# Start-up order of the mixing-matrix setup, split constant and router loads, and two chunks of token normalisation moved to GpSimd

A Trainium2 kernel in raw Bass, reviewed for correctness before it was run.

## The reference

~~~python
import numpy as np
import jax
import jax.numpy as jnp
def _softmax(x, axis=-1):
    return jax.nn.softmax(x, axis=axis)
def _gelu(x):
    return jax.nn.gelu(x, approximate=True)
def _silu(x):
    return jax.nn.silu(x)
def _sigmoid(x):
    return jax.nn.sigmoid(x)
def _layernorm(x, axis=-1, eps=1e-05):
    m = jnp.mean(x, axis=axis, keepdims=True)
    v = jnp.var(x, axis=axis, keepdims=True)
    return (x - m) / jnp.sqrt(v + eps)
def _scatter_add(tgt, idx, src, axis=0):
    return tgt.at[idx].add(src)
def _segment_sum(src, seg, n):
    return jax.ops.segment_sum(src, seg, n)
kernel_name = 'mk_metaformer_d1_conv_nchw512_r4_369be5'
def setup_inputs(seed: int=0):
    np.random.seed(seed)
    _w = jnp.asarray
    def _rec_inputs():
        import jax
        import jax.numpy as jnp
        _gk = jax.random.key(seed)
        x = -0.000125 + 0.9999 * jax.random.normal(jax.random.fold_in(_gk, 1), (16, 128, 16, 16), jnp.float32)
        return x
    x = _rec_inputs()
    def _L0_conv_setup():
        import jax, jax.numpy as jnp
        import numpy as np
        EPS = 1e-08
        def _compute_W(V, C, eps=EPS):
            W = jnp.eye(C, dtype=V.dtype)
            def step(W, v):
                v = v / (jnp.linalg.norm(v) + eps)
                W = W - 2.0 * jnp.outer(v, v @ W)
                return (W, None)
            W, _ = jax.lax.scan(step, W, V)
            return W
        key = jax.random.key(seed)
        k1, k2 = jax.random.split(key)
        x = jax.random.normal(k1, (16, 128, 16, 16), dtype=jnp.float32)
        V = jax.random.normal(k2, (32, 128), dtype=jnp.float32)
        return {'x': x, 'V': V}
    _L0_conv_all = _L0_conv_setup()
    _L0_conv_in = {k: v for k, v in _L0_conv_all.items() if k in ('V',)}
    del _L0_conv_all
    def _L0_ffn_setup():
        import jax, jax.numpy as jnp
        import numpy as np
        NUM_EXPERTS = 32
        GROUP_SIZE = 4
        NUM_GROUPS = NUM_EXPERTS // GROUP_SIZE
        C_CAP = 1.0
        key = jax.random.key(seed)
        ks = jax.random.split(key, 5)
        B, S, H = (16, 512, 128)
        D_FF = int(H * 4 * (2.0 / 3.0))
        x = jax.random.normal(ks[0], (B, S, H), dtype=jnp.float32)
        W_router = jax.random.normal(ks[1], (H, NUM_EXPERTS), dtype=jnp.float32) * (1.0 / np.sqrt(H))
        b_router = jnp.zeros((NUM_EXPERTS,), dtype=jnp.float32)
        W_up = jax.random.normal(ks[2], (NUM_GROUPS, H, D_FF), dtype=jnp.float32) * (1.0 / np.sqrt(H))
        b_up = jnp.zeros((NUM_GROUPS, D_FF), dtype=jnp.float32)
        W_down = jax.random.normal(ks[3], (NUM_EXPERTS, D_FF, H), dtype=jnp.float32) * (1.0 / np.sqrt(D_FF))
        b_down = jnp.zeros((NUM_EXPERTS, H), dtype=jnp.float32)
        return {'x': x, 'W_router': W_router, 'b_router': b_router, 'W_up': W_up, 'b_up': b_up, 'W_down': W_down, 'b_down': b_down}
    _L0_ffn_all = _L0_ffn_setup()
    _L0_ffn_in = {k: v for k, v in _L0_ffn_all.items() if k in ('W_router', 'b_router', 'W_up', 'b_up', 'W_down', 'b_down')}
    del _L0_ffn_all
    return {'x': x, 'L0_conv_V': _L0_conv_in['V'], 'L0_ffn_W_router': _L0_ffn_in['W_router'], 'L0_ffn_b_router': _L0_ffn_in['b_router'], 'L0_ffn_W_up': _L0_ffn_in['W_up'], 'L0_ffn_b_up': _L0_ffn_in['b_up'], 'L0_ffn_W_down': _L0_ffn_in['W_down'], 'L0_ffn_b_down': _L0_ffn_in['b_down']}
def reference(x, L0_conv_V, L0_ffn_W_router, L0_ffn_b_router, L0_ffn_W_up, L0_ffn_b_up, L0_ffn_W_down, L0_ffn_b_down):
    import jax
    import jax.numpy as jnp
    def _L0_conv_ref(x, V):
        import jax, jax.numpy as jnp
        import numpy as np
        EPS = 1e-08
        def _compute_W(V, C, eps=EPS):
            W = jnp.eye(C, dtype=V.dtype)
            def step(W, v):
                v = v / (jnp.linalg.norm(v) + eps)
                W = W - 2.0 * jnp.outer(v, v @ W)
                return (W, None)
            W, _ = jax.lax.scan(step, W, V)
            return W
        B, C, H, Wd = x.shape
        W = _compute_W(V, C)
        return jnp.einsum('oc,bchw->bohw', W, x)
    def _L0_ffn_ref(x, W_router, b_router, W_up, b_up, W_down, b_down):
        import jax, jax.numpy as jnp
        import numpy as np
        NUM_EXPERTS = 32
        GROUP_SIZE = 4
        NUM_GROUPS = NUM_EXPERTS // GROUP_SIZE
        C_CAP = 1.0
        B, S, H = x.shape
        bs = B * S
        E = NUM_EXPERTS
        k = min(int(bs * C_CAP) // E, bs)
        xf = x.reshape(bs, H)
        h = xf @ W_router + b_router
        Sm = jax.nn.softmax(h, axis=-1)
        G_ek, idx_ek = jax.lax.top_k(Sm.T, k)
        tokens = xf[idx_ek]
        D_FF = W_up.shape[-1]
        tok_g = tokens.reshape(NUM_GROUPS, GROUP_SIZE, k, H)
        up = jnp.einsum('gjkh,ghf->gjkf', tok_g, W_up) + b_up[:, None, None, :]
        act = jax.nn.silu(up).reshape(E, k, D_FF)
        Eout = jnp.einsum('ekf,efh->ekh', act, W_down) + b_down[:, None, :]
        weighted = G_ek[..., None] * Eout
        y = jnp.zeros((bs, H), dtype=x.dtype).at[idx_ek.reshape(-1)].add(weighted.reshape(-1, H))
        return y.reshape(B, S, H)
    def _gn(v, G=32, eps=1e-05):
        B_, C_, H_, W_ = v.shape
        g = v.reshape(B_, G, C_ // G, H_, W_)
        m = jnp.mean(g, axis=(2, 3, 4), keepdims=True)
        s = jnp.var(g, axis=(2, 3, 4), keepdims=True)
        return ((g - m) / jnp.sqrt(s + eps)).reshape(v.shape)
    def _ln_c(v, eps=1e-06):
        m = jnp.mean(v, axis=1, keepdims=True)
        s = jnp.var(v, axis=1, keepdims=True)
        return (v - m) / jnp.sqrt(s + eps)
    def _ln_t(v, eps=1e-05):
        m = jnp.mean(v, axis=-1, keepdims=True)
        s = jnp.var(v, axis=-1, keepdims=True)
        return (v - m) / jnp.sqrt(s + eps)
    def _to_tokens(v):
        B_, C_, H_, W_ = v.shape
        return v.reshape(B_, C_, H_ * W_).transpose(0, 2, 1)
    def _from_tokens(t, like):
        B_, C_, H_, W_ = like.shape
        return t.transpose(0, 2, 1).reshape(B_, C_, H_, W_)
    x = x + _L0_conv_ref(_ln_c(x), L0_conv_V)
    t = _to_tokens(x)
    t = t + _L0_ffn_ref(_ln_t(t), L0_ffn_W_router, L0_ffn_b_router, L0_ffn_W_up, L0_ffn_b_up, L0_ffn_W_down, L0_ffn_b_down)
    x = _from_tokens(t, x)
    return x
_drawn_inputs = setup_inputs
def setup_inputs(seed=0):
    import zlib
    import numpy as np
    out = dict(_drawn_inputs(seed))
    spreads = {'L0_ffn_b_router': (0.0, 0.8), 'L0_ffn_b_up': (0.0, 0.8), 'L0_ffn_b_down': (0.0, 0.765)}
    factors = {}
    for name, (base, spread) in spreads.items():
        noise = np.random.default_rng([zlib.crc32(name.encode()), seed]).standard_normal(out[name].shape)
        drawn = base * np.exp(spread * noise) if base else spread * noise
        out[name] = jnp.asarray(drawn.astype(out[name].dtype))
    for name, factor in factors.items():
        out[name] = (out[name] * factor).astype(out[name].dtype)
    return out
~~~

## The kernel before

This version passed the check below.

Parts that the change does not touch are left out, as marked.

~~~python
import numpy as np
from contextlib import ExitStack
import concourse.bass as bass
from concourse import mybir
IMAGES, C, SIDE = 16, 128, 16
PIX = SIDE * SIDE
TOK = IMAGES * PIX
E = 32
K = TOK // E
GROUPS = 8
PER = E // GROUPS
DFF = 341
HH = 32
P = 128
CH = TOK // 512
TPC = 4
TILES = TOK // P
ROW = C + E
FF = [(0, 128), (128, 128), (256, DFF - 256)]
FR = DFF - 256
LEVELS = HH.bit_length() - 1
FLOOR = 2.0 ** -102
FULL_EXP_ROUNDS, FULL_MAN_ROUNDS = 7, 23
QUARTERS = P // E
BLOCKS = 4
CANDS = 8 * QUARTERS * BLOCKS
DEPTH = 32
LIFT = 33 / 32
# ... lines 29 to 41 left out
XAHEAD = 4
XSLOTS = (3, 2, 2, 2, 1, 1, 1, 1, 1)
ACT_STATS = (2, 3, 4, 5, 6)
DVE_STATS = tuple(g for g in range(CH) if g not in ACT_STATS)
LATE_STATS = 4
SCALE_LAG = 3
KEYS_LAG = 6
FIRST_FINDS = 8
ON_PE = 6
SCATTERED = E - ON_PE
HOTS = 3
INTO = tuple((SCATTERED - 1 - e) % 2 for e in range(SCATTERED))
AHEAD = E
UNIT_SIZES = (2, 2, 4, 4, 4, 4, 4, 4, 4)
UNITS = tuple((sum(UNIT_SIZES[:k]), n) for k, n in enumerate(UNIT_SIZES))
UNIT_OF = tuple(k for k, n in enumerate(UNIT_SIZES) for _ in range(n))
# ... lines 58 to 92 left out
def metaformer_block(nc, x, V, w_router, b_router, w_up, b_up, w_down, b_down, c32, c16, ch16, ccol, out):
    f32, f16, bf16, i32 = mybir.dt.float32, mybir.dt.float16, mybir.dt.bfloat16, mybir.dt.int32
    ALU, ACT, AX = mybir.AluOpType, mybir.ActivationFunctionType, mybir.AxisListType
    rows = nc.dram_tensor("token_rows", (TOK, ROW), f32, kind="Internal").ap()
    acc = [nc.dram_tensor(f"acc{i}", (TOK, C), f32, kind="Internal").ap() for i in range(2)]
    ctx = ExitStack()
    with ctx:
        def sb(name, shape, dt=f32):
            return ctx.enter_context(nc.sbuf_tensor(name, shape, dt))
        def pb(name, shape, dt=f32):
            return ctx.enter_context(nc.psum_tensor(name, shape, dt))
        def sem(name):
            return ctx.enter_context(nc.semaphore(name))
        k32 = sb("k32", [P, C32_COLS])
        k16 = sb("k16", [P, C16_COLS], f16)
        kh16 = sb("kh16", [P, CH16_COLS], f16)
        def c_(name, n=P):
            return k32[0:n, slice(*C32[name])]
        ident, centre = c_("ident"), c_("centre")
# ... lines 112 to 119 left out
        X = sb("X", [P, CH, 512])
# ... lines 121 to 155 left out
        S = sb("S", [P, TILES, E])
# ... lines 157 to 210 left out
        pr = act[:, 1, :, :].rearrange("p j n -> p (j n)")[:, 0:CH * P].rearrange("p (g u e) -> p g u e", g=CH, u=TPC)
        y0, y1, ysum, yo = x1, xf, x1, X
        columns = wide16[:, :, :].rearrange("p i n -> p (i n)")
        def hot(k):
            w = wdn[:, (k % HOTS) * 8:(k % HOTS + 1) * 8, :, :]
            return w.rearrange("p e j c -> p (e j c)").bitcast(bf16)
        rest = key[:, :, :].rearrange("p g n -> p (g n)")[:, 0:ON_PE * C].rearrange("p (k c) -> p k c", k=ON_PE)
        S16 = S[:, :, :].rearrange("p t e -> p (t e)").bitcast(bf16)
        parts = [S16[:, 0:ON_PE * C], S16[:, CH * P:CH * P + ON_PE * C], zero[:, :].bitcast(bf16)[:, 0:ON_PE * C]]
        parts = [t.rearrange("p (k c) -> p k c", k=ON_PE) for t in parts]
        PZ = pb("PZ", [P, 4, 512])
        PT = pb("PT", [P, 2, 512])
        PM = pb("PM", [P, 2, 512])
        s_const = sem("constants_loaded")
        s_const16 = sem("counting_constants_loaded")
        s_v = sem("v_loaded")
        s_router = sem("router_loaded")
        s_x = [sem(f"x_loaded{g}") for g in range(CH)]
        s_wup = sem("w_up_loaded")
        s_wdn = sem("w_down_loaded")
        s_bup = sem("b_up_loaded")
        s_zero = sem("zero_ready")
        s_set = sem("w_setup_pe")
        s_setv = sem("w_setup_dve")
        s_vc = sem("v_products_ready")
        s_seta = sem("w_setup_act")
        s_fill = sem("fills_ready")
        s_wst = sem("stage_w_ready")
        s_wones = sem("warm_one_ready")
        s_top8 = sem("top8_ready")
        s_top8t = sem("top8_transposed")
        s_top8ts = sem("top8_transposed_in_sbuf")
# ... lines 243 to 265 left out
        dch = sem("dve_chain")
        ach = sem("act_chain")
        pch = sem("pool_chain")
        s_xt = sem("x_transposed")
        s_xts = sem("x_transposed_in_sbuf")
        s_z = sem("mixed_ready")
        s_st1 = sem("channel_stats_ready")
        s_rs1 = sem("channel_rstd_ready")
        s_x1 = sem("residual_ready")
        s_st2 = sem("token_stats_ready")
        s_sta = sem("channel_square_sums_ready")
        s_xf = sem("normalised_ready")
        s_zfree = sem("mixed_used")
        s_lg = sem("logits_ready")
        s_exp = sem("exp_ready")
        s_S = sem("softmax_ready")
        s_sT = sem("softmax_transposed")
        s_key = sem("keys_ready")
        s_rows_x = sem("rows_x_stored")
        s_rows_s = sem("rows_s_stored")
        s_acc0 = sem("acc0_filled")
        s_acc1 = sem("acc1_filled")
        s_sum = sem("count_sums_ready")
        s_tie = sem("tie_totals_ready")
        s_tieb = sem("tie_bases_ready")
# ... lines 291 to 298 left out
        s_idx = sem("indices_ready")
        s_g = [sem(f"gathered{k}") for k in range(len(UNITS))]
        s_gT = sem("gathered_transposed")
        s_gTs = sem("gathered_transposed_in_sbuf")
# ... lines 303 to 320 left out
        acc_v = [a.rearrange("(p g u) c -> g p u c", g=CH, u=TPC) for a in acc]
        def out_bank(g):
            return (PZ[:, 0, :], PZ[:, 1, :], PT[:, 0, :], PT[:, 1, :], PM[:, 0, :], PM[:, 1, :], PZ[:, 2, :], PZ[:, 3, :])[g]
        def down_bank(e):
            return (PZ[:, 2, 0:C], PZ[:, 3, 0:C], PM[:, 1, 0:C])[e % 3]
        def b4(t):
            return t.unsqueeze(2).to_broadcast([P, TPC, E])
        def per_chunk(t, g):
            return t[:, g * TPC:(g + 1) * TPC, :]
        @block.sync
        def _(sp):
            sp.dma_start(v_raw[:, :], V).then_inc(s_v, 16)
            sp.dma_start(k32[:, :], c32).then_inc(s_const, 16)
            for g in range(CH):
                sp.dma_start(X[:, g, :].rearrange("p (u n) -> p u n", u=TPC), x_v[g // 2, g % 2]).then_inc(s_x[g], 16)
            sp.dma_start(k16[:, :], c16).then_inc(s_const16, 16)
            sp.dma_start(kh16[:, :], ch16).then_inc(s_const16, 16)
            sp.dma_start(wup[:, :, :], w_up.rearrange("g c f -> c g f")).then_inc(s_wup, 16)
            for j, (f0, fn) in enumerate(FF):
                sp.dma_start(bup[0:fn, j, :], b_up[f0:f0 + fn, :]).then_inc(s_bup, 16)
            for j in range(2):
                sp.dma_start(wdn[:, :, j, :], w_down[:, j * P:(j + 1) * P, :].rearrange("e f c -> f e c")).then_inc(s_wdn, 16)
            sp.dma_start(wdn2[0:FR, :, :], w_down[:, 2 * P:DFF, :].rearrange("e f c -> f e c")).then_inc(s_wdn, 16)
            sp.dma_start(wdn2[FR:FR + 1, :, :], b_down.rearrange("(o e) c -> o e c", o=1)).then_inc(s_wdn, 16)
            sp.wait_ge(s_zero, 1)
            for q in range(4):
                sp.dma_start(acc[1][q * 1024:(q + 1) * 1024, :].rearrange("(p k) c -> p (k c)", p=P), zero[:, :]).then_inc(s_acc1, 16)
            for g in range(CH + 2):
                if g < CH:
                    sp.wait_ge(s_x1, TPC * (g + 1))
                    sp.dma_start(acc_v[0][g], per_chunk(x1, g)).then_inc(s_acc0, 16)
                if g >= 2:
                    sp.wait_ge(s_S, g - 1)
                    sp.dma_start(rows_v[g - 2, :, :, C:ROW], per_chunk(S, g - 2)).then_inc(s_rows_s, 16)
            for g in range(CH):
                sp.wait_ge(s_xf, g + 1)
                sp.dma_start(rows_v[g, :, :, 0:C], per_chunk(xf, g)).then_inc(s_rows_x, 16)
            sp.wait_ge(s_idx, 1)
            sp.dma_start(columns, ccol.to_broadcast([P, TOK])).then_inc(s_col, 16)
            sp.wait_ge(s_sc[0], 16 * INTO.count(0))
            for g in range(CH):
                sp.dma_start(per_chunk(y0, g), acc_v[0][g]).then_inc(s_y[g], 16)
            for g in range(CH):
                sp.wait_ge(s_yo, g + 1)
                sp.dma_start(out_v[g // 2, g % 2], yo[:, g, :].rearrange("p (u n) -> p u n", u=TPC)).then_inc(s_out, 16)
            sp.wait_ge(s_out, 16 * CH)
        @block.gpsimd
        def _(pool):
            nch = [0]
            def link(ins):
                nch[0] += 1
                ins.then_inc(pch, 1)
                pool.wait_ge(pch, nch[0])
            link(nc.gpsimd.memset(mhalf[:, :], -0.5))
            nc.gpsimd.memset(zero[:, :], 0.0).then_inc(s_zero, 1)
            pool.wait_ge(s_const16, 32)
            nc.gpsimd.tensor_scalar(same_guess[:, :], same_expert, LIFT / (QUARTERS * BLOCKS), None, ALU.mult).then_inc(s_same, 1)
            def channel_rstd(g):
                if g in ACT_STATS:
                    pool.wait_ge(s_sta, ACT_STATS.index(g) + 1)
                    link(nc.gpsimd.tensor_scalar(ve1[:, g, :], sq_sum1[:, g, :], 1.0 / C, 1e-6, ALU.mult, ALU.add))
                else:
                    pool.wait_ge(s_st1, TPC * (DVE_STATS.index(g) + 1))
                    link(nc.gpsimd.tensor_scalar(ve1[:, g, :], mv1[:, g, :, 1], 1e-6, None, ALU.add))
                nc.gpsimd.tensor_tensor(rs1[:, g, :], ve1[:, g, :], mhalf[:, :], ALU.pow).then_inc(s_rs1, 1)
            for g in range(XAHEAD):
                channel_rstd(g)
            for g in range(CH + SCALE_LAG):
                if g < CH:
                    pool.wait_ge(s_st2, g + 1)
                    link(nc.gpsimd.tensor_tensor(rs2[:, g, :], ve2[:, g, :], mhalf[:, :], ALU.pow))
                    pool.wait_ge(s_zfree, g + 1)
                    L = lg[:, g, :, :]
                    link(nc.gpsimd.tensor_tensor(L, L, b4(rs2[:, g, :]), ALU.mult))
                    if g == 0:
                        pool.wait_ge(s_router, 32)
                    nc.gpsimd.tensor_tensor(L, L, router_b[:, :].unsqueeze(1).to_broadcast([P, TPC, E]), ALU.subtract).then_inc(s_bias, 1)
                if 2 <= g < 2 + CH - XAHEAD:
                    channel_rstd(XAHEAD - 2 + g)
                if g >= SCALE_LAG:
                    h = g - SCALE_LAG
                    pool.wait_ge(s_smr, h + 1)
                    nc.gpsimd.tensor_tensor(per_chunk(S, h), pr[:, h, :, :], b4(rsm[:, h, :]), ALU.mult).then_inc(s_S, 1)
            pool.wait_ge(s_S, CH)
            nc.gpsimd.memset(act[64:P, :, 2, :], 1.0).then_inc(s_fill, 1)
            def gather(e):
                pool.wait_ge(s_idx, e + 1)
                nc.gpsimd.indirect_dma_start(
                    out=xg[:, e, :], out_offset=None, in_=rows[:, :],
                    in_offset=bass.IndirectOffsetOnAxis(ap=idx[:, e:e + 1], axis=0)).then_inc(s_g[UNIT_OF[e]], 16)
            def scatter(e):
                pool.wait_ge(s_eo, e + 1)
                i = INTO[e]
                if e >= 2:
                    pool.wait_ge(s_sc[i], 16 * INTO[:e].count(i))
                nc.gpsimd.indirect_dma_start(
                    out=acc[i][:, :], out_offset=bass.IndirectOffsetOnAxis(ap=idx[:, e:e + 1], axis=0),
                    in_=eo[:, e, :], in_offset=None, compute_op=ALU.add).then_inc(s_sc[i], 16)
            pool.wait_ge(s_rows_x, 16 * CH)
            pool.wait_ge(s_rows_s, 16 * CH)
            pool.wait_ge(s_acc0, 16 * CH)
            pool.wait_ge(s_acc1, 16 * 4)
            for e in range(AHEAD):
                gather(e)
# ... lines 425 to 429 left out
                e += 1
            while e < SCATTERED:
                scatter(e)
                e += 1
        @block.scalar
        def _(a):
            nch = [0]
            def link(ins):
                nch[0] += 1
                ins.then_inc(ach, 1)
                a.wait_ge(ach, nch[0])
            a.dma_start(router[:, :], w_router).then_inc(s_router, 16)
            a.dma_start(router_b[:, :], b_router.rearrange("(o e) -> o e", o=1).to_broadcast([P, E])).then_inc(s_router, 16)
            a.wait_ge(s_wones, 1)
            nc.scalar.activation(warm[:, 1:2], warm[:, 0:1], ACT.Sqrt)
            a.wait_ge(s_vsq, 1)
            nc.scalar.activation(v_norm[:, 1:2], v_norm[:, 0:1], ACT.Sqrt).then_inc(s_seta, 1)
            def copy_x(g):
                a.wait_ge(s_xt, g + 1)
                if g in ACT_STATS:
                    for u in range(TPC):
                        ins = nc.scalar.activation(xT[:, g, u, :], PT[:, g % 2, u * P:(u + 1) * P], ACT.Copy,
                                                   accum_out=sum1[:, g, u:u + 1])
                    ins.then_inc(s_xts, 1)
                    a.wait_ge(s_xts, g + 1)
                    link(nc.scalar.activation(neg_mean1[:, g, :], sum1[:, g, :], ACT.Copy, scale=-1.0 / C))
                    for u in range(TPC):
                        ins = nc.scalar.activation(xf[:, g * TPC + u, :], xT[:, g, u, :], ACT.Square, bias=neg_mean1[:, g, u:u + 1],
                                                   accum_out=sq_sum1[:, g, u:u + 1])
                    ins.then_inc(s_sta, 1)
                else:
                    nc.scalar.activation(xT[:, g, :, :], PT[:, g % 2, :].rearrange("p (u c) -> p u c", u=TPC), ACT.Copy).then_inc(s_xts, 1)
            def exps(g):
# ... lines 463 to 485 left out
            while done < CH:
                keys(done)
                done += 1
            def normalise(g):
                for u in range(TPC):
                    t = g * TPC + u
                    ins = nc.scalar.activation(xf[:, t, :], x1[:, t, :], ACT.Identity, bias=shift2[:, g, u:u + 1], scale=rs2[:, g, u:u + 1])
                ins.then_inc(s_xf, 1)
            a.wait_ge(s_shift, 1)
            normalise(0)
            a.wait_ge(s_high, 1)
            with nc.allow_low_precision(reason="a sum of at most CH * P signs is exact in float16"):
                nc.scalar.activation(junk_a[:, :], keys2, ACT.Sign, bias=high[:, 0:1], scale=-1.0, accum_out=cnt_a[:, 0:1]).then_inc(s_cnta, 1)
            for g in range(1, CH - 1):
                normalise(g)
            a.wait_ge(s_selp, 2)
            nc.scalar.activation(selT[:, 1, :], PT[:, 1, :], ACT.Copy).then_inc(s_selp2, 1)
            normalise(CH - 1)
            a.wait_ge(s_base, 2)
            for g in range(GROUPS // 2, GROUPS):
                nc.scalar.activation(cum[:, g, 0:P], PZ[:, 1, (g - GROUPS // 2) * P:(g - GROUPS // 2 + 1) * P], ACT.Identity,
                                     bias=base[:, g:g + 1]).then_inc(s_cuma, 1)
            nc.scalar.activation(warm[:, 1:2], warm[:, 0:1], ACT.Silu)
            for k, (e0, n) in enumerate(UNITS):
                a.wait_ge(s_gT, k + 1)
                if k >= 2:
                    a.wait_ge(s_up, 3 * (k - 1))
                nc.scalar.activation(xgT[:, k % 2, 0:n * P], PT[:, 0, 0:n * P], ACT.Copy).then_inc(s_gTs, 1)
                if k == 0:
                    a.wait_ge(s_bup, 48)
                    a.wait_ge(s_fill, 1)
                for j, (f0, fn) in enumerate(FF):
                    a.wait_ge(s_up, 3 * k + j + 1)
                    if k >= 2 and j == 0:
                        a.wait_ge(s_dn, UNITS[k - 1][0])
                    src = PT[0:fn, 1, 0:n * P] if (3 * k + j) % 2 == 0 else PM[0:fn, 0, 0:n * P]
                    nc.scalar.activation(act[0:fn, k % 2, j, 0:n * P], src, ACT.Silu, bias=bup[0:fn, j, e0 // PER:e0 // PER + 1]).then_inc(s_act, 1)
            a.wait_ge(s_rows_x, 16 * CH)
            a.wait_ge(s_sc[1], 16 * INTO.count(1))
            for g in range(CH):
                a.dma_start(per_chunk(y1, g), acc_v[1][g]).then_inc(s_y[g], 16)
            for g in range(CH):
                a.wait_ge(s_yT, g + 1)
                nc.scalar.activation(yo[:, g, :], out_bank(g), ACT.Copy).then_inc(s_yo, 1)
        @block.vector
        def _(v):
            nch = [0]
            def link(ins):
                nch[0] += 1
                ins.then_inc(dch, 1)
# ... lines 536 to 543 left out
                for _ in range(n):
                    join_stats1()
                    g, u = DVE_STATS[tiles[0] // TPC], tiles[0] % TPC
                    if u == 0:
                        v.wait_ge(s_xts, g + 1)
                    nc.vector.bn_stats(bn1[:, g, u, :], xT[:, g, u, :]).then_inc(dch, 1)
                    nch[0] += 1
                    waiting.append((g, u, nch[0]))
                    tiles[0] += 1
            nc.vector.memset(warm[:, 0:1], 1.0).then_inc(s_wones, 1)
            v.wait_ge(s_v, 16)
            nc.vector.scalar_tensor_tensor(v_sq[:, :], v_raw[:, :], 1.0, v_raw[:, :], ALU.mult, ALU.mult, accum_out=v_norm[:, 0:1]).then_inc(s_vsq, 1)
            v.wait_ge(s_const, 16)
            nc.vector.tensor_copy(cb[:, 0:C], centre)
            v.wait_ge(s_set, 1)
            nc.vector.tensor_scalar(cb[:, C:C + E], PM[:, 1, 0:E], -1.0, None, ALU.mult)
            nc.vector.tensor_scalar(stage_w[:, C + E:C + 2 * E], PM[:, 1, 0:E], -1.0, None, ALU.mult).then_inc(s_setv, 1)
            v.wait_ge(s_seta, 1)
            link(nc.vector.tensor_scalar(v_norm[:, 1:2], v_norm[:, 1:2], 1e-8, None, ALU.add))
            link(nc.vector.reciprocal(v_norm[:, 2:3], v_norm[:, 1:2]))
            nc.vector.tensor_scalar(v_vb[:, 0:C], v_raw[:, :], v_norm[:, 2:3], None, ALU.mult).then_inc(s_setv, 1)
            v.wait_ge(s_set, 2)
            nc.vector.tensor_copy(v_t[:, :], PM[:, 0, 0:HH]).then_inc(s_setv, 1)
            v.wait_ge(s_set, 3)
            nc.vector.tensor_tensor(gm[:, :, :], PM[0:HH, 1, 0:HH].unsqueeze(1).to_broadcast([HH, LEVELS, HH]),
                                    c_("merge", HH).rearrange("p (l h) -> p l h", l=LEVELS), ALU.mult)
            link(nc.vector.tensor_tensor(g0[:, :], PM[0:HH, 1, 0:HH], c_("merge0", HH), ALU.mult))
            nc.vector.scalar_tensor_tensor(Tt[:, :], gm[:, 0, :], -4.0, c_("two_eye", HH), ALU.mult, ALU.add)
            nc.vector.scalar_tensor_tensor(Tm[:, :], g0[:, :], -4.0, c_("two_eye", HH), ALU.mult, ALU.add).then_inc(s_setv, 1)
            v.wait_ge(s_set, 4)
            nc.vector.tensor_copy(v_c[:, :], PZ[0:HH, 0, 0:C])
            nc.vector.tensor_copy(v_vb[:, C:C + E], PZ[0:HH, 0, C:C + E]).then_inc(s_vc, 1)
            for l in range(1, LEVELS):
                if l > 2:
                    stats1()
                v.wait_ge(s_set, 3 + 2 * l)
                nc.vector.tensor_copy(Am[:, :], PM[0:HH, 0, 0:HH]).then_inc(s_setv, 1)
                if l > 1:
                    stats1()
                v.wait_ge(s_set, 4 + 2 * l)
                nc.vector.tensor_tensor(Tm[:, :], Tm[:, :], PM[0:HH, 1, 0:HH], ALU.subtract)
                nc.vector.tensor_tensor(Tt[:, :], Tt[:, :], PM[0:HH, 1, HH:2 * HH], ALU.subtract).then_inc(s_setv, 1)
            n = 2 + 2 * LEVELS
            stats1(1)
            v.wait_ge(s_set, n + 1)
            nc.vector.tensor_copy(t_vb[:, :], PM[0:HH, 0, 0:C + E]).then_inc(s_setv, 1)
            stats1(2)
            join_stats1()
            v.wait_ge(s_set, n + 2)
            nc.vector.tensor_tensor(stage_w[:, 0:C + E], cb[:, :], PM[:, 1, 0:C + E], ALU.subtract).then_inc(s_wst, 1)
            def zview(g, lo, n):
                return PZ[:, 2 * (g % 2):2 * (g % 2) + 2, 0:2 * (C + 2 * E)].rearrange("p k (w c) -> p k w c", w=2)[:, :, :, lo:lo + n]
            def residual(g):
                v.wait_ge(s_rs1, g + 1)
                for u in range(TPC):
                    if u % 2 == 0:
                        v.wait_ge(s_z, 2 * g + u // 2 + 1)
                    z = PZ[:, 2 * (g % 2) + u // 2, (u % 2) * (C + 2 * E):(u % 2) * (C + 2 * E) + C]
                    nc.vector.scalar_tensor_tensor(x1[:, g * TPC + u, :], z, rs1[:, g, u:u + 1], xT[:, g, u, :],
                                                   ALU.mult, ALU.add).then_inc(s_x1, 1)
            def stats2(g):
                v.wait_ge(s_x1, TPC * (g + 1))
                for u in range(TPC):
                    ins = nc.vector.bn_stats(bn2[:, g, u, :], x1[:, g * TPC + u, :])
                nch[0] += 1
                ins.then_inc(dch, 1)
                return nch[0]
            def aggregate(g, at):
                v.wait_ge(dch, at)
                for u in range(TPC):
                    ins = nc.vector.bn_aggr(mv2[:, g, u, :], bn2[:, g, u, :])
                nch[0] += 1
                ins.then_inc(dch, 1)
                return nch[0]
            def for_rstd(g, at):
                v.wait_ge(dch, at)
                nc.vector.tensor_scalar(ve2[:, g, :], mv2[:, g, :, 1], 1e-5, None, ALU.add).then_inc(s_st2, 1)
            def b22(t):
                return t.rearrange("p (k w) -> p k w", k=2).unsqueeze(3).to_broadcast([P, 2, 2, E])
            def logits(g):
                L22 = lg[:, g, :, :].rearrange("p (k w) e -> p k w e", k=2)
                nc.vector.tensor_tensor(L22, zview(g, C, E), b22(rs1[:, g, :]), ALU.mult).then_inc(dch, 1)
                nch[0] += 1
                return nch[0]
# ... lines 628 to 639 left out
            def leading(b):
                v.wait_ge(s_key, (b + 1) * CH // BLOCKS)
                link(nc.vector.max(lead[:, b, :], block(keys2, b)))
                nc.vector.tensor_copy(eighth[:, b:b + 1], lead[:, b, 7:8]).then_inc(s_lead, 1)
            for g in range(CH + SCALE_LAG):
# ... lines 645 to 658 left out
                if g == CH + 1:
                    nc.vector.scalar_tensor_tensor(shift2[:, :, :], mv2[:, :, :, 0], -1.0, rs2[:, :, :], ALU.mult, ALU.mult).then_inc(s_shift, 1)
                    leading(0)
                if g == CH + 2:
# ... lines 663 to 670 left out
            for b in range(BLOCKS):
                nc.vector.scalar_tensor_tensor(block(upto, b), block(keys2, b), high[:, 0:1], block(keys2, b), ALU.is_le, ALU.mult).then_inc(dch, 1)
                nch[0] += 1
            for b in range(BLOCKS):
                v.wait_ge(dch, nch[0] - BLOCKS + 1 + b)
                nc.vector.max(top8[:, b, :], block(upto, b)).then_inc(s_top8, 1)
            v.wait_ge(s_top8t, 1)
            nc.vector.tensor_copy(top8t[:, :], PT[0:8 * BLOCKS, 0, 0:P]).then_inc(s_top8ts, 1)
            v.wait_ge(s_cands, 1)
            link(nc.vector.tensor_copy(cands[:, 0, :], PT[0:E, 1, 0:CANDS]))
# ... lines 681 to 696 left out
            nc.vector.tensor_copy(thr_row[:, :].rearrange("p (u e) -> p u e", u=QUARTERS),
                                  PT[0:1, 0, 0:E].unsqueeze(1).to_broadcast([1, QUARTERS, E])).then_inc(s_thrrow, 1)
            v.wait_ge(s_nmissed, 1)
            nc.vector.tensor_copy(flag[:, :], PM[0:1, 1, 0:1]).then_inc(s_flag, 1)
# ... lines 701 to 744 left out
            link(nc.vector.tensor_copy(tot[:, :], PZ[:, 0:2, :].rearrange("p k (g n) -> p (k g) n", n=P)[:, :, P - 1]))
            nc.vector.tensor_copy(cum[:, :, P:P + 1], c_("tile_start").unsqueeze(1).to_broadcast([P, GROUPS, 1])).then_inc(s_tot, 1)
            v.wait_ge(s_base, 1)
            ins = nc.vector.tensor_copy(base[:, :], PM[:, 1, 0:GROUPS])
# ... lines 749 to 753 left out
            def one_hot(g):
                link(nc.vector.tensor_scalar(after[:, g, :], slots16, base[:, g:g + 1], None, ALU.is_ge))
                nc.vector.scalar_tensor_tensor(onehot[:, g, :], slots16, bend[:, g:g + 1], after[:, g, :], ALU.is_lt, ALU.mult).then_inc(s_oh, 1)
            def token_number(e):
                v.wait_ge(s_find, e + 1)
                link(nc.vector.tensor_scalar(junk2[:, :], PZ[:, e % 2, 0:P], c_("slot_col"), None, ALU.is_le, ALU.add,
                                             accum_out=below[:, e:e + 1]))
                nc.vector.scalar_tensor_tensor(idx[:, e:e + 1], below[:, e:e + 1], float(TILES), PZ[:, e % 2, P:P + 1],
                                               ALU.mult, ALU.add).then_inc(s_idx, 1)
                if e % PER == PER - 1 and e // PER + 2 < GROUPS:
                    one_hot(e // PER + 2)
# ... lines 765 to 768 left out
            def split(lo, hi):
                r = slice(lo, hi)
                whole = eo[:, SCATTERED + lo:SCATTERED + hi, :]
                link(nc.vector.tensor_copy(parts[0][:, r, :], whole))
                link(nc.vector.tensor_tensor(rest[:, r, :], whole, parts[0][:, r, :], ALU.subtract))
                link(nc.vector.tensor_copy(parts[1][:, r, :], rest[:, r, :]))
                nc.vector.tensor_tensor(parts[2][:, r, :], rest[:, r, :], parts[1][:, r, :], ALU.subtract).then_inc(s_part, 1)
            one_hot(0)
            one_hot(1)
            found = 0
            for e in range(E):
                while found < finds_before_down(e):
                    token_number(found)
                    found += 1
                    if found == E:
                        v.wait_ge(s_idx, E)
                        link(nc.vector.tensor_scalar(slot_token[:, :], idx[:, SCATTERED:E], -float(TOK // 2), None, ALU.add))
                if e == SCATTERED:
                    v.wait_ge(s_col, 16)
# ... lines 788 to 794 left out
                v.wait_ge(s_dn, e + 1)
                nc.vector.tensor_scalar(eo[:, e, :], down_bank(e), xg[:, e, C + e:C + e + 1], None, ALU.mult).then_inc(s_eo, 1)
            v.wait_ge(s_eo, E)
            split(ON_PE // 2, ON_PE)
            for k in range(HOTS, ON_PE):
                token_onehot(k)
            for g in range(CH):
                v.wait_ge(s_y[g], 32)
                nc.vector.tensor_tensor(per_chunk(ysum, g), per_chunk(y0, g), per_chunk(y1, g), ALU.add).then_inc(s_ys, 1)
        @block.tensor
        def _(pe):
            mm = nc.tensor.matmul
            tiles = [0]
            def x_transpose(n=1):
                for _ in range(n):
                    g, u = tiles[0] // TPC, tiles[0] % TPC
                    tiles[0] += 1
                    if u == 0:
                        pe.wait_ge(s_x[g], 16)
                        if g >= 2:
                            pe.wait_ge(s_xts, g - 1)
                    ins = nc.tensor.transpose(PT[:, g % 2, u * P:(u + 1) * P], X[:, g, u * P:(u + 1) * P], ident)
                    if u == TPC - 1:
                        ins.then_inc(s_xt, 1)
            pe.wait_ge(s_const, 16)
            pe.wait_ge(s_router, 32)
            v_n = v_vb[:, 0:C]
            mm(PM[:, 1, 0:E], centre, router[:, :], start=True, stop=True).then_inc(s_set, 1)
            pe.wait_ge(s_setv, 2)
            nc.tensor.transpose(PM[:, 0, 0:HH], v_n, c_("ident", HH)[:, 0:HH]).then_inc(s_set, 1)
            x_transpose(1)
            pe.wait_ge(s_setv, 3)
            mm(PM[0:HH, 1, 0:HH], v_t[:, :], v_t[:, :], start=True, stop=True).then_inc(s_set, 1)
            mm(PZ[0:HH, 0, 0:C + E], v_t[:, :], cb[:, :], start=True, stop=True).then_inc(s_set, 1)
            x_transpose(XSLOTS[0])
            for l in range(1, LEVELS):
                pe.wait_ge(s_setv, 2 + 2 * l)
                mm(PM[0:HH, 0, 0:HH], gm[:, l, :], Tm[:, :], start=True, stop=True).then_inc(s_set, 1)
                x_transpose(XSLOTS[2 * l - 1])
                pe.wait_ge(s_setv, 3 + 2 * l)
                mm(PM[0:HH, 1, 0:HH], Tt[:, :], Am[:, :], start=True, stop=True)
                mm(PM[0:HH, 1, HH:2 * HH], Am[:, :], Tt[:, :], start=True, stop=True).then_inc(s_set, 1)
                x_transpose(XSLOTS[2 * l])
            n = 2 + 2 * LEVELS
            pe.wait_ge(s_setv, n)
            pe.wait_ge(s_vc, 1)
            mm(PM[0:HH, 0, 0:C + E], Tt[:, :], v_vb[:, :], start=True, stop=True).then_inc(s_set, 1)
            x_transpose(1)
            pe.wait_ge(s_setv, n + 1)
            mm(PM[:, 1, 0:C + E], v_c[:, :], t_vb[:, :], start=True, stop=True).then_inc(s_set, 1)
            x_transpose(XAHEAD * TPC - tiles[0])
            def keys_transpose(g):
                pe.wait_ge(s_S, g + 1)
                if g >= 2:
                    pe.wait_ge(s_key, g - 1)
                nc.tensor.transpose(PM[:, g % 2, 0:P], per_chunk(S, g).rearrange("p u e -> p (u e)"), ident).then_inc(s_sT, 1)
            pe.wait_ge(s_wst, 1)
            for g in range(CH + KEYS_LAG):
                if g < CH:
                    if g >= 2:
                        pe.wait_ge(s_zfree, g - 1)
                    W_ = C + 2 * E
                    for u in range(TPC):
                        ins = mm(PZ[:, 2 * (g % 2) + u // 2, (u % 2) * W_:(u % 2 + 1) * W_], X[:, g, u * P:(u + 1) * P], stage_w[:, :],
                                 start=True, stop=True)
                        if u % 2:
                            ins.then_inc(s_z, 1)
# ... lines 862 to 867 left out
            pe.wait_ge(s_xts, CH)
            for b in range(BLOCKS):
                pe.wait_ge(s_lead, b + 1)
                ins = mm(PT[:, 1, 0:1], same_guess[:, :], eighth[:, b:b + 1], start=(b == 0), stop=(b == BLOCKS - 1))
            ins.then_inc(s_guess, 1)
            pe.wait_ge(s_cnta, 1)
            mm(PM[:, 0, 0:1], same_expert_m2, cnt_a[:, 0:1], start=True, stop=True).then_inc(s_sum, 1)
            pe.wait_ge(s_top8, BLOCKS)
            nc.tensor.transpose(PT[0:8 * BLOCKS, 0, 0:P], top8[:, :, :].rearrange("p b r -> p (b r)"), ident).then_inc(s_top8t, 1)
            pe.wait_ge(s_top8ts, 1)
            for u in range(QUARTERS):
# ... lines 879 to 882 left out
            pe.wait_ge(s_thr, 1)
            nc.tensor.transpose(PT[0:1, 0, 0:E], thr32[:, :], ident[0:E, 0:E]).then_inc(s_thrt, 1)
            pe.wait_ge(s_missed, 1)
            for j in range(1, 4):
                ins = mm(PM[0:1, 1, 0:1], missed[0:E, j:j + 1], ones16[0:E, :], start=j == 1, stop=j == 3)
            ins.then_inc(s_nmissed, 1)
            pe.wait_ge(s_thrrow, 1)
            nc.tensor.transpose(PT[:, 1, 0:1], thr_row[:, :], ident[0:1, 0:1]).then_inc(s_thrcol, 1)
            pe.wait_ge(s_flag, 1)
            failed = pe.alloc_register("failed_pe")
            pe.reg_load(failed, flag[0:1, 0:1])
            with pe.If_ne(failed, 0):
                with pe.Fori(0, FULL_EXP_ROUNDS + FULL_MAN_ROUNDS) as i:
                    pe.wait_ge(s_fcnt, i + 1)
                    mm(PM[:, 0, 0:1], same_expert, cnt[:, 0:1], start=True, stop=True).then_inc(s_fsum, 1)
                pe.wait_ge(s_fcnt, FULL_EXP_ROUNDS + FULL_MAN_ROUNDS + 1)
                mm(PM[:, 1, 0:1], same_expert, cnt[:, 0:1], start=True, stop=False)
                pe.wait_ge(s_tie, 1)
                mm(PM[:, 1, 0:1], earlier_u, tie_tot[:, :], start=False, stop=True).then_inc(s_tieb, 1)
                pe.wait_ge(s_fsel, 1)
            def select_transpose(half, g):
# ... lines 904 to 922 left out
            pe.wait_ge(s_tot, 1)
            mm(PM[:, 1, 0:GROUPS], earlier_tile, tot[:, :], start=True, stop=True).then_inc(s_base, 1)
            def find(e):
                g, q = e // PER, e % PER
# ... lines 927 to 931 left out
                r = slice(q * TILES, (q + 1) * TILES)
                mm(PZ[:, e % 2, 0:P + 1], onehot[r, g, :], cum[r, g, 0:P + 1], start=True, stop=True).then_inc(s_find, 1)
            finds = [0]
            def find_up_to(n):
# ... lines 936 to 947 left out
            def up(k):
                e0, n = UNITS[k]
                pe.wait_ge(s_gTs, k + 1)
                for j, (f0, fn) in enumerate(FF):
# ... lines 952 to 955 left out
                    dst = PT[0:fn, 1, 0:n * P] if at % 2 == 0 else PM[0:fn, 0, 0:n * P]
                    mm(dst, wup[:, e0 // PER, f0:f0 + fn], xgT[:, k % 2, 0:n * P], start=True, stop=True).then_inc(s_up, 1)
            def down(k):
                e0, n = UNITS[k]
# ... lines 960 to 981 left out
            pe.wait_ge(s_idx, E)
            pe.wait_ge(s_act, 3 * len(UNITS))
            pe.wait_ge(s_eo, E)
            for k in range(ON_PE):
# ... lines 986 to 996 left out
_INS = ["x", "L0_conv_V", "L0_ffn_W_router", "L0_ffn_b_router", "L0_ffn_W_up", "L0_ffn_b_up", "L0_ffn_W_down", "L0_ffn_b_down"]
def kernel(**inputs):
# ... lines 999 to 1005 left out
    args = [nc.dram_tensor(f"in_{n}", a.shape, mybir.dt.from_np(a.dtype), kind="ExternalInput").ap() for n, a in arrays.items()]
    out = nc.dram_tensor("out_0", (IMAGES, C, PIX), mybir.dt.float32, kind="ExternalOutput").ap()
# ... lines 1008 to 1011 left out
~~~

## The change

The change shortens the start of the kernel. The constants and the router load are each split over two semaphores, so the Householder setup can begin once the identities and V have arrived; the V transpose now precedes the router product, whose result moves to columns 256 onward of its PSUM bank. Later, the token normalisation of the last two chunks moves from ScalarE to GpSimd, and the row stores are reordered to follow whichever engine finishes first. The arithmetic should stay the same.

~~~diff
--- before.py
+++ after.py
@@ -220,12 +220,14 @@
         parts = [t.rearrange("p (k c) -> p k c", k=ON_PE) for t in parts]
         PZ = pb("PZ", [P, 4, 512])
         PT = pb("PT", [P, 2, 512])
         PM = pb("PM", [P, 2, 512])
-        s_const = sem("constants_loaded")
+        s_const = sem("identities_loaded")
+        s_merge = sem("merge_constants_loaded")
         s_const16 = sem("counting_constants_loaded")
         s_v = sem("v_loaded")
         s_router = sem("router_loaded")
+        s_router_b = sem("router_bias_loaded")
         s_x = [sem(f"x_loaded{g}") for g in range(CH)]
         s_wup = sem("w_up_loaded")
         s_wdn = sem("w_down_loaded")
         s_bup = sem("b_up_loaded")
@@ -274,8 +276,9 @@
         s_x1 = sem("residual_ready")
         s_st2 = sem("token_stats_ready")
         s_sta = sem("channel_square_sums_ready")
         s_xf = sem("normalised_ready")
+        s_xfp = sem("normalised_by_pool_ready")
         s_zfree = sem("mixed_used")
         s_lg = sem("logits_ready")
         s_exp = sem("exp_ready")
         s_S = sem("softmax_ready")
@@ -329,9 +332,10 @@
             return t[:, g * TPC:(g + 1) * TPC, :]
         @block.sync
         def _(sp):
             sp.dma_start(v_raw[:, :], V).then_inc(s_v, 16)
-            sp.dma_start(k32[:, :], c32).then_inc(s_const, 16)
+            sp.dma_start(k32[:, 0:2 * P], c32[:, 0:2 * P]).then_inc(s_const, 16)
+            sp.dma_start(k32[:, 2 * P:C32_COLS], c32[:, 2 * P:C32_COLS]).then_inc(s_merge, 16)
             for g in range(CH):
                 sp.dma_start(X[:, g, :].rearrange("p (u n) -> p u n", u=TPC), x_v[g // 2, g % 2]).then_inc(s_x[g], 16)
             sp.dma_start(k16[:, :], c16).then_inc(s_const16, 16)
             sp.dma_start(kh16[:, :], ch16).then_inc(s_const16, 16)
@@ -351,10 +355,13 @@
                     sp.dma_start(acc_v[0][g], per_chunk(x1, g)).then_inc(s_acc0, 16)
                 if g >= 2:
                     sp.wait_ge(s_S, g - 1)
                     sp.dma_start(rows_v[g - 2, :, :, C:ROW], per_chunk(S, g - 2)).then_inc(s_rows_s, 16)
-            for g in range(CH):
-                sp.wait_ge(s_xf, g + 1)
+            for g in (0, CH - 1, 1, 2, 3, 4, CH - 2, 5):
+                if g < CH - 2:
+                    sp.wait_ge(s_xf, g + 1)
+                else:
+                    sp.wait_ge(s_xfp, CH - g)
                 sp.dma_start(rows_v[g, :, :, 0:C], per_chunk(xf, g)).then_inc(s_rows_x, 16)
             sp.wait_ge(s_idx, 1)
             sp.dma_start(columns, ccol.to_broadcast([P, TOK])).then_inc(s_col, 16)
             sp.wait_ge(s_sc[0], 16 * INTO.count(0))
@@ -392,16 +399,24 @@
                     pool.wait_ge(s_zfree, g + 1)
                     L = lg[:, g, :, :]
                     link(nc.gpsimd.tensor_tensor(L, L, b4(rs2[:, g, :]), ALU.mult))
                     if g == 0:
-                        pool.wait_ge(s_router, 32)
+                        pool.wait_ge(s_router_b, 16)
                     nc.gpsimd.tensor_tensor(L, L, router_b[:, :].unsqueeze(1).to_broadcast([P, TPC, E]), ALU.subtract).then_inc(s_bias, 1)
                 if 2 <= g < 2 + CH - XAHEAD:
                     channel_rstd(XAHEAD - 2 + g)
                 if g >= SCALE_LAG:
                     h = g - SCALE_LAG
                     pool.wait_ge(s_smr, h + 1)
                     nc.gpsimd.tensor_tensor(per_chunk(S, h), pr[:, h, :, :], b4(rsm[:, h, :]), ALU.mult).then_inc(s_S, 1)
+            def normalise(g):
+                link(nc.gpsimd.tensor_tensor(per_chunk(xf, g), per_chunk(x1, g), mv2[:, g, :, 0].unsqueeze(2).to_broadcast([P, TPC, C]), ALU.subtract))
+                nc.gpsimd.tensor_tensor(per_chunk(xf, g), per_chunk(xf, g), rs2[:, g, :].unsqueeze(2).to_broadcast([P, TPC, C]),
+                                        ALU.mult).then_inc(s_xfp, 1)
+            pool.wait_ge(s_sta, len(ACT_STATS))
+            normalise(CH - 1)
+            pool.wait_ge(s_top8, BLOCKS)
+            normalise(CH - 2)
             pool.wait_ge(s_S, CH)
             nc.gpsimd.memset(act[64:P, :, 2, :], 1.0).then_inc(s_fill, 1)
             def gather(e):
                 pool.wait_ge(s_idx, e + 1)
@@ -438,9 +453,9 @@
                 nch[0] += 1
                 ins.then_inc(ach, 1)
                 a.wait_ge(ach, nch[0])
             a.dma_start(router[:, :], w_router).then_inc(s_router, 16)
-            a.dma_start(router_b[:, :], b_router.rearrange("(o e) -> o e", o=1).to_broadcast([P, E])).then_inc(s_router, 16)
+            a.dma_start(router_b[:, :], b_router.rearrange("(o e) -> o e", o=1).to_broadcast([P, E])).then_inc(s_router_b, 16)
             a.wait_ge(s_wones, 1)
             nc.scalar.activation(warm[:, 1:2], warm[:, 0:1], ACT.Sqrt)
             a.wait_ge(s_vsq, 1)
             nc.scalar.activation(v_norm[:, 1:2], v_norm[:, 0:1], ACT.Sqrt).then_inc(s_seta, 1)
@@ -495,13 +510,12 @@
             normalise(0)
             a.wait_ge(s_high, 1)
             with nc.allow_low_precision(reason="a sum of at most CH * P signs is exact in float16"):
                 nc.scalar.activation(junk_a[:, :], keys2, ACT.Sign, bias=high[:, 0:1], scale=-1.0, accum_out=cnt_a[:, 0:1]).then_inc(s_cnta, 1)
-            for g in range(1, CH - 1):
+            for g in range(1, CH - 2):
                 normalise(g)
             a.wait_ge(s_selp, 2)
             nc.scalar.activation(selT[:, 1, :], PT[:, 1, :], ACT.Copy).then_inc(s_selp2, 1)
-            normalise(CH - 1)
             a.wait_ge(s_base, 2)
             for g in range(GROUPS // 2, GROUPS):
                 nc.scalar.activation(cum[:, g, 0:P], PZ[:, 1, (g - GROUPS // 2) * P:(g - GROUPS // 2 + 1) * P], ACT.Identity,
                                      bias=base[:, g:g + 1]).then_inc(s_cuma, 1)
@@ -552,19 +566,19 @@
                     tiles[0] += 1
             nc.vector.memset(warm[:, 0:1], 1.0).then_inc(s_wones, 1)
             v.wait_ge(s_v, 16)
             nc.vector.scalar_tensor_tensor(v_sq[:, :], v_raw[:, :], 1.0, v_raw[:, :], ALU.mult, ALU.mult, accum_out=v_norm[:, 0:1]).then_inc(s_vsq, 1)
-            v.wait_ge(s_const, 16)
-            nc.vector.tensor_copy(cb[:, 0:C], centre)
-            v.wait_ge(s_set, 1)
-            nc.vector.tensor_scalar(cb[:, C:C + E], PM[:, 1, 0:E], -1.0, None, ALU.mult)
-            nc.vector.tensor_scalar(stage_w[:, C + E:C + 2 * E], PM[:, 1, 0:E], -1.0, None, ALU.mult).then_inc(s_setv, 1)
             v.wait_ge(s_seta, 1)
             link(nc.vector.tensor_scalar(v_norm[:, 1:2], v_norm[:, 1:2], 1e-8, None, ALU.add))
             link(nc.vector.reciprocal(v_norm[:, 2:3], v_norm[:, 1:2]))
             nc.vector.tensor_scalar(v_vb[:, 0:C], v_raw[:, :], v_norm[:, 2:3], None, ALU.mult).then_inc(s_setv, 1)
+            v.wait_ge(s_set, 1)
+            nc.vector.tensor_copy(v_t[:, :], PM[:, 0, 0:HH]).then_inc(s_setv, 1)
             v.wait_ge(s_set, 2)
-            nc.vector.tensor_copy(v_t[:, :], PM[:, 0, 0:HH]).then_inc(s_setv, 1)
+            nc.vector.tensor_copy(cb[:, 0:C], centre)
+            nc.vector.tensor_scalar(cb[:, C:C + E], PM[:, 1, 256:256 + E], -1.0, None, ALU.mult).then_inc(s_setv, 1)
+            nc.vector.tensor_scalar(stage_w[:, C + E:C + 2 * E], PM[:, 1, 256:256 + E], -1.0, None, ALU.mult)
+            v.wait_ge(s_merge, 16)
             v.wait_ge(s_set, 3)
             nc.vector.tensor_tensor(gm[:, :, :], PM[0:HH, 1, 0:HH].unsqueeze(1).to_broadcast([HH, LEVELS, HH]),
                                     c_("merge", HH).rearrange("p (l h) -> p l h", l=LEVELS), ALU.mult)
             link(nc.vector.tensor_tensor(g0[:, :], PM[0:HH, 1, 0:HH], c_("merge0", HH), ALU.mult))
@@ -816,17 +830,18 @@
                     ins = nc.tensor.transpose(PT[:, g % 2, u * P:(u + 1) * P], X[:, g, u * P:(u + 1) * P], ident)
                     if u == TPC - 1:
                         ins.then_inc(s_xt, 1)
             pe.wait_ge(s_const, 16)
-            pe.wait_ge(s_router, 32)
             v_n = v_vb[:, 0:C]
-            mm(PM[:, 1, 0:E], centre, router[:, :], start=True, stop=True).then_inc(s_set, 1)
+            pe.wait_ge(s_setv, 1)
+            nc.tensor.transpose(PM[:, 0, 0:HH], v_n, c_("ident", HH)[:, 0:HH]).then_inc(s_set, 1)
+            pe.wait_ge(s_router, 16)
+            mm(PM[:, 1, 256:256 + E], centre, router[:, :], start=True, stop=True).then_inc(s_set, 1)
             pe.wait_ge(s_setv, 2)
-            nc.tensor.transpose(PM[:, 0, 0:HH], v_n, c_("ident", HH)[:, 0:HH]).then_inc(s_set, 1)
+            mm(PM[0:HH, 1, 0:HH], v_t[:, :], v_t[:, :], start=True, stop=True).then_inc(s_set, 1)
+            pe.wait_ge(s_setv, 3)
+            mm(PZ[0:HH, 0, 0:C + E], v_t[:, :], cb[:, :], start=True, stop=True).then_inc(s_set, 1)
             x_transpose(1)
-            pe.wait_ge(s_setv, 3)
-            mm(PM[0:HH, 1, 0:HH], v_t[:, :], v_t[:, :], start=True, stop=True).then_inc(s_set, 1)
-            mm(PZ[0:HH, 0, 0:C + E], v_t[:, :], cb[:, :], start=True, stop=True).then_inc(s_set, 1)
             x_transpose(XSLOTS[0])
             for l in range(1, LEVELS):
                 pe.wait_ge(s_setv, 2 + 2 * l)
                 mm(PM[0:HH, 0, 0:HH], gm[:, l, :], Tm[:, :], start=True, stop=True).then_inc(s_set, 1)
~~~

## The check

The check is the build for the chip, then a run in the instruction-level simulator with its race detector on. The run must end, and the outputs must be finite and agree with the reference within bounds. The ways it can end:

A. it passes
B. a data race: two accesses to the same memory (SBUF, PSUM or DRAM) that nothing orders, a PSUM bank conflict among them
C. a semaphore race: a wait that different increments can meet, or an increment or clear that is not ordered with a wait and can change what the wait sees
D. deadlock or hang: instructions wait on each other for ever, whether the build finds the cycle, the simulator stops, or the run times out
E. NaN or inf turns up in an output or on the way
F. wrong values: finite, but they differ from the reference by more than the check allows
G. a read of memory that was never written or still holds another tile's data, or an access out of bounds
H. the build refuses the kernel: no space, an operand or instruction that the hardware rules do not allow, or a check of the builder such as low-precision accumulation
I. the chip stops the program with an error

## The review, before the run

**Setup counts.** `s_setv` now counts `v_vb` (1), `v_t` (2), `cb` (3) and `Tm` (4). `s_set` counts the V transpose (1), the router product (2), V·Vᵀ (3) and the PZ product (4). The totals before the level loop are unchanged, so the waits `2 + 2 * l` and `3 + 2 * l` still match. Each semaphore has one incrementing engine. No cycle appears.

**PM bank 1 (least trust).** PM is `[P, 2, 512]` in fp32, so `PM[:, 1, :]` is exactly one 2 KiB bank.
- TensorE writes `PM[:, 1, 256:256 + E]` and raises `s_set` to 2.
- VectorE waits for 2, copies `centre`, then reads that slice twice, into `cb[:, C:C + E]` and into `stage_w[:, C + E:C + 2 * E]`.
- TensorE next waits only for `pe.wait_ge(s_setv, 2)`, which is the `v_t` copy. VectorE issues that copy before either read.
- TensorE then runs `mm(PM[0:HH, 1, 0:HH], v_t[:, :], v_t[:, :], ...)` into the same bank, partitions 0–31.

Nothing orders this write against the two reads. The `cb` read raises `s_setv` to 3, but TensorE waits for 3 only after issuing the product. The `stage_w` read has no increment of its own and is covered only by `s_setv` 4.

Columns 0:32 and 256:288 are disjoint, so no value is overwritten. The Trainium skill's page "PSUM — Partial Sum Buffer" says the conflict is per bank and 32-partition quadrant, disjoint columns included. The reads cover all 128 partitions, quadrant 0 among them.

The timing makes a real overlap plausible. If the router has already arrived, `s_setv` 2 releases TensorE while VectorE has only a 128-column copy before its first PSUM read. The old order was safe: both reads preceded `s_setv` 1, and the V·Vᵀ product waited for 3.

The visible rest of the kernel keeps concurrent engines in separate banks. `down_bank` spends three banks on 128-column results, `find` alternates `PZ[:, e % 2]`, and `s_z` rises only when a bank is finished.

**Other setup buffers.** PM bank 0 is safe: transpose, `s_set` 1, copy, and the next write comes after `s_setv` 4. `cb` is complete before `s_setv` 3 releases the PZ product. `stage_w` is covered by `s_wst`.

**Constants.** VectorE lost its `s_const` wait, but `s_set` 2 follows TensorE's wait. `s_merge` guards `merge`, `merge0` and `two_eye`. This needs `ident` and `centre` in the first 256 columns. The layout is not shown, but the split and the name fit.

**Router.** `router` is guarded by `s_router` 16 and `router_b` by `s_router_b` 16. One DMA feeds each.

**GpSimd normalisation.**
- `x1` and `mv2` are complete, because the pool has waited for `s_st2` up to CH; that increment follows the statistics and their aggregation.
- `rs2` is the pool's own linked result.
- The in-place second pass over `xf` is behind `link`.
- Chunk 6 of `xf` was ScalarE's Square scratch, and `s_sta >= 5` covers it. Chunk 7 is not in `ACT_STATS`.
- `(x - mean) * rstd` equals the former scale and shift up to rounding.

**Row stores.** ScalarE raises `s_xf` six times, for chunks 0–5. The pool raises `s_xfp` for chunk 7, then 6. `CH - g` gives 1 and 2, which match. Eight stores still meet `s_rows_x` at `16 * CH`. The pool's wait for `s_top8` depends on selection work that needs only earlier pool output, so no hang is visible. The reuse of `xf` as `y1` and of `x1` as `y0` comes after the stores and scatters.

**Numerics and uninitialised reads.** The setup data flow is equivalent. `start=True` in bank 1 clears written-bits, not the router data.

Chances: A 0.15, B 0.76, C 0.02, D 0.02, E 0.01, F 0.01, G 0.01, H 0.01, I 0.01.
Forecast: B.

## The result

The version failed with a data race.

~~~text
PsumBankConflict: PSUM bank conflict (core 0): DVE READ(PM) and the earlier PE WRITE(PM) both use PSUM bank 7, partitions 0-31, and nothing orders them: the earlier instruction is PE instruction #3 and engine DVE is only synchronized with PE instructions through #2. Two engines may not access one 2048-byte PSUM bank within the same 32-partition quadrant at the same time, reads included and whether or not their bytes overlap (here partitions 0-31 on PE and 0-127 on DVE): the bank is one single-ported RAM per partition and the hardware does not arbitrate. On trn2 the NEFF runs to completion and NRT reports TRAINIUM_NC_ERROR_TYPE_PSUM_COLLISION (NRT_EXEC_COMPLETED_WITH_ERR, code 1004), a colliding read can return corrupted data and a colliding Activation or DVE write is mostly dropped; measured for every pairing of a PE write, an Activation read or write and a DVE read or write in one block, clean across quadrants and across banks. Order the two with a semaphore wait, or put them on different banks. (neuron-cc's scheduler fences such pairs, in a pass concourse does not run; Tile serializes the accesses to each PSUM bank.)
Prior Instruction I-1574 :  PE Matmult wait:S[w_setup_dve]>=2 out=[dt.float32@PM_set+512:[[1024, 32], [1, 32]]] in=[dt.float32@v_t_set:[[32, 128], [1, 32]], dt.float32@v_t_set:[[32, 128], [1, 32]]] start_tensor_calc=True stop_tensor_calc=True tile_size=(128, 32) tile_position=(0, 0)  update:S[w_setup_pe]++1
Current Instruction I-830 : DVE TensorScalarPtr out=[dt.float32@cb_set+128:[[160, 128], [1, 32]]] in=[dt.float32@PM_set+768:[[1024, 128], [1, 32]], -1] op0=AluOpType.mult reverse0=False op1=AluOpType.bypass reverse1=False apply_transpose=False is_tensor_scalar_addr=False is_scalar_tensor_tensor=False is_tensor_tensor_scan=False negate_second_output=False  update:S[w_setup_dve]++1
~~~

## The repair

A later version passed the same check. Against the failing version:

~~~diff
--- before.py
+++ after.py
@@ -406,24 +406,26 @@
                     channel_rstd(XAHEAD - 2 + g)
                 if g >= SCALE_LAG:
                     h = g - SCALE_LAG
                     pool.wait_ge(s_smr, h + 1)
                     nc.gpsimd.tensor_tensor(per_chunk(S, h), pr[:, h, :, :], b4(rsm[:, h, :]), ALU.mult).then_inc(s_S, 1)
             def normalise(g):
                 link(nc.gpsimd.tensor_tensor(per_chunk(xf, g), per_chunk(x1, g), mv2[:, g, :, 0].unsqueeze(2).to_broadcast([P, TPC, C]), ALU.subtract))
                 nc.gpsimd.tensor_tensor(per_chunk(xf, g), per_chunk(xf, g), rs2[:, g, :].unsqueeze(2).to_broadcast([P, TPC, C]),
                                         ALU.mult).then_inc(s_xfp, 1)
+                pool.wait_ge(s_xfp, CH - g)
             pool.wait_ge(s_sta, len(ACT_STATS))
             normalise(CH - 1)
             pool.wait_ge(s_top8, BLOCKS)
             normalise(CH - 2)
             pool.wait_ge(s_S, CH)
             nc.gpsimd.memset(act[64:P, :, 2, :], 1.0).then_inc(s_fill, 1)
+            pool.wait_ge(s_fill, 1)
             def gather(e):
                 pool.wait_ge(s_idx, e + 1)
                 nc.gpsimd.indirect_dma_start(
                     out=xg[:, e, :], out_offset=None, in_=rows[:, :],
                     in_offset=bass.IndirectOffsetOnAxis(ap=idx[:, e:e + 1], axis=0)).then_inc(s_g[UNIT_OF[e]], 16)
             def scatter(e):
                 pool.wait_ge(s_eo, e + 1)
                 i = INTO[e]
                 if e >= 2:
@@ -569,20 +571,20 @@
             nc.vector.scalar_tensor_tensor(v_sq[:, :], v_raw[:, :], 1.0, v_raw[:, :], ALU.mult, ALU.mult, accum_out=v_norm[:, 0:1]).then_inc(s_vsq, 1)
             v.wait_ge(s_seta, 1)
             link(nc.vector.tensor_scalar(v_norm[:, 1:2], v_norm[:, 1:2], 1e-8, None, ALU.add))
             link(nc.vector.reciprocal(v_norm[:, 2:3], v_norm[:, 1:2]))
             nc.vector.tensor_scalar(v_vb[:, 0:C], v_raw[:, :], v_norm[:, 2:3], None, ALU.mult).then_inc(s_setv, 1)
             v.wait_ge(s_set, 1)
             nc.vector.tensor_copy(v_t[:, :], PM[:, 0, 0:HH]).then_inc(s_setv, 1)
             v.wait_ge(s_set, 2)
             nc.vector.tensor_copy(cb[:, 0:C], centre)
-            nc.vector.tensor_scalar(cb[:, C:C + E], PM[:, 1, 256:256 + E], -1.0, None, ALU.mult).then_inc(s_setv, 1)
-            nc.vector.tensor_scalar(stage_w[:, C + E:C + 2 * E], PM[:, 1, 256:256 + E], -1.0, None, ALU.mult)
+            nc.vector.tensor_scalar(cb[:, C:C + E], PZ[:, 2, 0:E], -1.0, None, ALU.mult).then_inc(s_setv, 1)
+            nc.vector.tensor_scalar(stage_w[:, C + E:C + 2 * E], PZ[:, 2, 0:E], -1.0, None, ALU.mult)
             v.wait_ge(s_merge, 16)
             v.wait_ge(s_set, 3)
             nc.vector.tensor_tensor(gm[:, :, :], PM[0:HH, 1, 0:HH].unsqueeze(1).to_broadcast([HH, LEVELS, HH]),
                                     c_("merge", HH).rearrange("p (l h) -> p l h", l=LEVELS), ALU.mult)
             link(nc.vector.tensor_tensor(g0[:, :], PM[0:HH, 1, 0:HH], c_("merge0", HH), ALU.mult))
             nc.vector.scalar_tensor_tensor(Tt[:, :], gm[:, 0, :], -4.0, c_("two_eye", HH), ALU.mult, ALU.add)
             nc.vector.scalar_tensor_tensor(Tm[:, :], g0[:, :], -4.0, c_("two_eye", HH), ALU.mult, ALU.add).then_inc(s_setv, 1)
             v.wait_ge(s_set, 4)
             nc.vector.tensor_copy(v_c[:, :], PZ[0:HH, 0, 0:C])
@@ -829,19 +831,19 @@
                             pe.wait_ge(s_xts, g - 1)
                     ins = nc.tensor.transpose(PT[:, g % 2, u * P:(u + 1) * P], X[:, g, u * P:(u + 1) * P], ident)
                     if u == TPC - 1:
                         ins.then_inc(s_xt, 1)
             pe.wait_ge(s_const, 16)
             v_n = v_vb[:, 0:C]
             pe.wait_ge(s_setv, 1)
             nc.tensor.transpose(PM[:, 0, 0:HH], v_n, c_("ident", HH)[:, 0:HH]).then_inc(s_set, 1)
             pe.wait_ge(s_router, 16)
-            mm(PM[:, 1, 256:256 + E], centre, router[:, :], start=True, stop=True).then_inc(s_set, 1)
+            mm(PZ[:, 2, 0:E], centre, router[:, :], start=True, stop=True).then_inc(s_set, 1)
             pe.wait_ge(s_setv, 2)
             mm(PM[0:HH, 1, 0:HH], v_t[:, :], v_t[:, :], start=True, stop=True).then_inc(s_set, 1)
             pe.wait_ge(s_setv, 3)
             mm(PZ[0:HH, 0, 0:C + E], v_t[:, :], cb[:, :], start=True, stop=True).then_inc(s_set, 1)
             x_transpose(1)
             x_transpose(XSLOTS[0])
             for l in range(1, LEVELS):
                 pe.wait_ge(s_setv, 2 + 2 * l)
                 mm(PM[0:HH, 0, 0:HH], gm[:, l, :], Tm[:, :], start=True, stop=True).then_inc(s_set, 1)
~~~

## Which parts matter

Each of these was run through the same check:

- the repair without its part at lines 421 to 421 (from `def gather(e):`) of the failing version: passed the check
- only the part of the repair at lines 578 to 579 (from `nc.vector.tensor_scalar(cb[:, C:C + E], PM[:, 1, 256:256 + E], -1.0, N`) of the failing version: read memory that it had not written, or went out of bounds ("RuntimeError: Attempt to read data for psum tensor PZ (id: 1) accessed memory that's uninitialized")
- the repair without its part at lines 415 to 415 (from `pool.wait_ge(s_sta, len(ACT_STATS))`) of the failing version: failed with a data race ("RaceCondition: Serialization hazard (Pool instruction with Q7 core 4 writing SBUF partitions 64-79 then Pool instruction with Q7 core 0 writing SBUF partitions 64-79): the earlier instruction is Pool instruction #60 and engine Pool is only synchronized with Pool instructions through #59 when the current instruction issues; two Q7 cores both reading, or both writing, the same 16 SBUF partitions at the same time can corrupt data and hang the Pool engine (seen on trn2 hardware). Make the Pool engine wait for the earlier instruction's completion before it is")
- the repair without its part at lines 838 to 838 (from `mm(PM[:, 1, 256:256 + E], centre, router[:, :], start=True, stop=True)`) of the failing version: read memory that it had not written, or went out of bounds ("RuntimeError: Attempt to read data for psum tensor PZ (id: 1) accessed memory that's uninitialized")
- only the part of the repair at lines 415 to 415 (from `pool.wait_ge(s_sta, len(ACT_STATS))`) of the failing version: failed with a data race, as before
- only the part of the repair at lines 421 to 421 (from `def gather(e):`) of the failing version: failed with a data race, as before

## Why

**The fault.** Three lines cause it. TensorE puts the router product in `PM[:, 1, 256:256 + E]`. It then waits only for `pe.wait_ge(s_setv, 2)` and issues `mm(PM[0:HH, 1, 0:HH], v_t[:, :], v_t[:, :], start=True, stop=True)`. Both results lie in `PM[:, 1, :]`, which is 512 fp32 values, one 2048-byte bank.

VectorE raises `s_setv` to 2 with the `v_t` copy. After that it waits for `s_set` 2, copies `centre`, and reads `PM[:, 1, 256:256 + E]` twice. So the count that releases TensorE's write comes from an instruction ahead of both reads.

The message fits this count. TensorE's first three instructions are the V transpose, the router product and V·Vᵀ, and the conflict names PE instruction #3. VectorE's wait for `s_set` 2 covers PE instructions through #2. The offsets agree too: `PM_set+512` is column 0 of the second bank and `PM_set+768` is column 256. The write uses partitions 0-31 and the read 0-127, so quadrant 0 is shared. No bytes overlap, and the rule does not need them to.

Before the change, both reads preceded `s_setv` 1 and V·Vᵀ waited for 3.

**The cure.** The repair moves the product and its two readers to `PZ[:, 2, 0:E]` (lines 578 to 579 and 838). V·Vᵀ may still run during the reads, but it now uses another bank. The PZ product goes to `PZ[0:HH, 0, 0:C + E]`, also another bank. The next visible write to `PZ[:, 2, ...]` is in the main loop after `pe.wait_ge(s_wst, 1)`, which VectorE raises after both reads. This removes the conflict and does not merely hide it.

The two places go together. With only the readers moved, or with the whole repair except line 838, the simulator stopped at a read of uninitialised PZ.

**A second fault behind it.** Without `pool.wait_ge(s_xfp, CH - g)` the repaired kernel fails with a Pool race: core 4 writing partitions 64-79, then core 0 writing them. The only visible compute instruction on Pool that starts at partition 64 is `nc.gpsimd.memset(act[64:P, :, 2, :], 1.0)`. It must therefore be the second instruction, by inference, since the message names neither.

In the version before the change the last S multiply was directly followed by `pool.wait_ge(s_S, CH)`, which ordered it before the memset. The change put `normalise` between them. Its second `tensor_tensor` raises `s_xfp`, for which Pool never waited. The new wait orders it.

That wait alone still left a data race, so it does not cure the first report.

**Not needed.** `pool.wait_ge(s_fill, 1)` is not required by this check: the repair passes without it. Whether the new `s_xfp` wait is needed after both calls of `normalise` or only after the last was not run. The same holds for keeping bank 1 and moving the increment to 3 to after the `stage_w` read, with V·Vᵀ waiting for `s_setv` 3.

## On a chip

It could do harm: the Trainium skill's page "PSUM — Partial Sum Buffer" reports that a TensorE write and a VectorE access in one bank and quadrant at the same time raise an error (status 1004), and that colliding reads mostly return wrong data, disjoint columns included. Whether these two instructions would overlap in time on a chip is not shown. For the Pool race, the tool message says that such overlaps can corrupt data and hang the engine, as seen on trn2 hardware.

## The review in hindsight

The review was right about the reported failure. The deciding step was to ask which instruction raises `s_setv` to 2, and to find that "VectorE issues that copy before either read". It then applied the rule per bank and quadrant, so the disjoint columns did not reassure it.

It has one real flaw. Under "GpSimd normalisation" it stopped at "The in-place second pass over `xf` is behind `link`" and did not ask what follows that second pass. The second `tensor_tensor` raises `s_xfp` with no wait on Pool. The next Pool compute instruction is the memset of `act[64:P, :, 2, :]`, whose start partition differs. The wait between them, `pool.wait_ge(s_S, CH)`, was met by the earlier S multiplies and says nothing of the normalisation. Those lines are all printed, and the run without the part at line 415 shows that this is a race of its own.

## What to carry to other kernels

When setup steps are reordered, find for each wait the instruction that raises the count to that value, and check that every access it must cover is that instruction or comes before it. In PSUM do this by bank and 32-partition quadrant: moving a result to other columns of the same bank does not keep two engines apart. When work is inserted on GpSimd before an existing wait, check that the wait still covers the last instruction before it, above all if the next one starts at another partition. After one race is found, keep looking, because a first report can hide a second.
